# A change to a kernel

A Trainium2 kernel in raw Bass. Each change is traced through the code before it is run; then its result is given, and at the end why.

## The inputs

The reference program's inputs, by name, type and shape:

~~~text
x: float32 [2, 1024, 256]
ctx_1024: float32 [2, 77, 256]
g_xattn: float32 [1]
g_ffn: float32 [1]
L0_xattn_Wq: float32 [256, 256]
L0_xattn_bq: float32 [256]
L0_xattn_Wk: float32 [256, 256]
L0_xattn_bk: float32 [256]
L0_xattn_Wv: float32 [256, 256]
L0_xattn_bv: float32 [256]
L0_xattn_Wo: float32 [256, 256]
L0_xattn_bo: float32 [256]
L0_ffn_router_w: float32 [8, 256]
L0_ffn_w1: float32 [8, 256, 1024]
L0_ffn_b1: float32 [8, 1024]
L0_ffn_w2: float32 [8, 1024, 256]
L0_ffn_b2: float32 [8, 256]
~~~

## The kernel

This version passes the check below.

~~~python
from contextlib import ExitStack
import numpy as np
import concourse.bass as bass
from concourse import mybir
ALU = mybir.AluOpType
ACT = mybir.ActivationFunctionType
F32 = mybir.dt.float32
BF16 = mybir.dt.bfloat16
FP16 = mybir.dt.float16
I32 = mybir.dt.int32
U32 = mybir.dt.uint32
AX_X = mybir.AxisListType.X
P = 128
B = 2
T = 1024
N = B * T
D = 256
DH = D // P
H = 16
HD = D // H
HH = H // DH
L = 77
E = 8
F = 1024
FT = F // P
CAP = -(-3 * N // (2 * E))
CT = CAP // P
NCH = N // P
CB = T // P
KT = -(-HH * L // P)
KW = KT * P
W = DH * KW
NT = DH * KT
EPS = 1e-5
PIECES = ((0, 4), (4, NT))
COARSE = 4
FINE = 2
GENERAL = 32
LIMIT = 1e-10
GUESS = (0.0497, -0.1, 0.22)
C_ID = 0
C_TRI = C_ID + P
C_ONE = C_TRI + P
C_HEAD = C_ONE + P
C_IND = C_HEAD + HH
C_IOTA = C_IND + NT * H
C_REV = C_IOTA + E
C_BASE = C_REV + E
C_ROW = C_BASE + E
C_ALL = C_ROW + 1
def constants():
    c = np.zeros((P, C_ALL), np.float32)
    neg = np.zeros((2 * H, W), np.float32)
    r = np.arange(P)
    c[:, C_ID:C_ID + P] = np.eye(P)
    c[:, C_TRI:C_TRI + P] = r[:, None] < r[None, :]
    c[:, C_ONE:C_ONE + P] = 1
    c[:, C_HEAD:C_HEAD + HH] = r[:, None] // HD == np.arange(HH)
    hk = np.arange(KW)
    head = np.where(hk < HH * L, hk // L, -1)
    sel = (np.arange(L)[:, None] == np.where(head >= 0, hk % L, -1)).astype(np.float32)
    for g in range(DH):
        hg = np.where(head >= 0, head + g * HH, -1)
        ind = hg.reshape(KT, P).T[:, :, None] == np.arange(H)
        c[:, C_IND + g * KT * H:C_IND + (g + 1) * KT * H] = ind.reshape(P, KT * H)
        neg[:, g * KW:(g + 1) * KW] = np.where(hg[None, :] == np.arange(2 * H)[:, None] % H, -1, 0)
    c[:, C_IOTA:C_IOTA + E] = np.arange(E)
    c[:, C_REV:C_REV + E] = E - np.arange(E)
    c[:, C_BASE:C_BASE + E] = np.arange(E) * CAP
    c[:, C_ROW] = E * CAP + r
    return {"cst": c, "sel": sel, "neg": neg}
class Link:
    def __init__(self, eng, sem):
        self.eng, self.sem, self.n, self.base = eng, sem, 0, 0
    def at(self, base):
        self.base, self.n = base, 0
    def __call__(self, ins):
        self.n += 1
        ins.then_inc(self.sem, 1)
        self.eng.wait_ge(self.sem, self.base + self.n)
def flamingo_layer(nc, x_d, ctx_d, gx_d, gf_d, wq_d, bq_d, wk_d, bk_d, wv_d, bv_d, wo_d, bo_d,
                   rw_d, w1_d, b1_d, w2_d, b2_d, cst_d, sel_d, neg_d, out_d):
    with ExitStack() as ctx:
        def sb(name, shape, dt=F32):
            return ctx.enter_context(nc.sbuf_tensor(name, shape, dt))
        def psum(name, shape, dt=F32):
            return ctx.enter_context(nc.psum_tensor(name, shape, dt))
        def sem(name):
            return ctx.enter_context(nc.semaphore(name))
        def sems(name, n=B):
            return [sem(f"{name}{i}") for i in range(n)]
        cst = sb("cst", [P, C_ALL])
        ident = cst[:, C_ID:C_ID + P]
        identb = sb("identb", [P, P], BF16)
        trib = sb("trib", [P, P], BF16)
        onesb = sb("onesb", [P, P], BF16)
        ones_row = cst[0:1, C_ONE:C_ONE + P]
        ind32 = cst[:, C_IND:C_IND + NT * H].rearrange("p (t h) -> p t h", t=NT)
        indb = sb("indb", [P, NT, H], BF16)
        indh = sb("indh", [P, NT, H], FP16)
        negb = sb("negb", [P, W], BF16)
        nega = sb("nega", [P, W], BF16)
        wq = sb("wq", [P, DH, D])
        wk = sb("wk", [P, DH, D])
        wv = sb("wv", [P, DH, D])
        wo = sb("wo", [P, DH, D])
        rows = sb("rows", [8, P])
        bcol = sb("bcol", [P, 4])
        bqs = sb("bqs", [P, DH])
        bvr = sb("bvr", [1, D])
        bob = sb("bob", [P, D])
        gcol = sb("gcol", [P, 2])
        tg = sb("tg", [P, 2])
        eps = sb("eps", [P, 1])
        rw = sb("rw", [E, D])
        rwT = sb("rwT", [P, DH, E])
        b1r = sb("b1r", [E * FT, P])
        b1T = sb("b1T", [P, E * FT])
        cx = sb("cx", [L, B, D])
        cxT = sb("cxT", [P, B, DH, L])
        sel = sb("sel", [L, KW])
        neg32 = sb("neg32", [2 * H, W])
        vs = sb("vs", [L, B, D])
        kT = sb("kT", [P, B, DH, L])
        ksum = sb("ksum", [P, B * DH])
        KB = sb("KB", [P, B, W])
        VB = sb("VB", [P, B, NT, P])
        x = sb("x", [P, NCH, D])
        x1 = sb("x1", [P, NCH, D])
        stats = sb("stats", [P, NCH, 6])
        mv = sb("mv", [P, NCH, 2])
        sd = sb("sd", [P, NCH])
        rs = sb("rs", [P, NCH])
        xn = sb("xn", [P, B, D])
        xnT = sb("xnT", [P, B, DH, P])
        qT = sb("qT", [P, DH, N])
        r16 = sb("r16", [P, B, W], BF16)
        msk = sb("msk", [P, B, W], BF16)
        rlo = sb("rlo", [P, B, W], FP16)
        r32 = sb("r32", [P, B, W])
        flag = sb("flag", [P, 2])
        flagi = sb("flagi", [1, 1], I32)
        off = sb("off", [P, B, H])
        cnt = sb("cnt", [P, B, H])
        step = sb("step", [P, B, H])
        rest = sb("rest", [P, B, H])
        parts = sb("parts", [P, B, 2 * H], BF16)
        partsT = sb("partsT", [P, B, P], BF16)
        oT = sb("oT", [P, B, DH, P])
        lg = sb("lg", [P, NCH, E])
        lmax = sb("lmax", [P, NCH])
        oh = sb("oh", [P, NCH, E])
        ohb = sb("ohb", [P, NCH, E], BF16)
        t3 = sb("t3", [P, NCH, E])
        t2 = sb("t2", [P, NCH])
        pos = sb("pos", [P, NCH])
        base = sb("base", [P, NCH])
        kept = sb("kept", [P, NCH])
        gate = sb("gate", [P, NCH])
        dstf = sb("dstf", [P, NCH])
        dsti = sb("dsti", [P, NCH], I32)
        srci = sb("srci", [P, NCH], I32)
        w1 = sb("w1", [P, 2, DH, F])
        w2 = sb("w2", [P, 2, FT, D])
        b2b = sb("b2b", [P, 2, D])
        bufr = sb("bufr", [P, 2, CT, D])
        bufT = sb("bufT", [P, 2, DH, CAP])
        hT = sb("hT", [P, FT, CAP])
        eo = sb("eo", [P, 2, CT, D])
        yg = qT[:].rearrange("p g n -> p (g n)").rearrange("p (c d) -> p c d", c=NCH)
        buf_d = nc.dram_tensor("dispatch_rows", [E * CAP + P, D], F32).ap()
        eo_d = nc.dram_tensor("expert_rows", [E * CAP, D], F32).ap()
        S = [psum(f"S{s}", [P, 3 * 512]) for s in range(B)]
        X = [psum(f"X{s}", [P, 512]) for s in range(B)]
        XT = [X[s][0:2 * H, 64:128].bitcast(BF16) for s in range(B)]
        s_cst = sem("s_cst")
        s_x = sems("s_x", 4)
        s_wk = sem("s_wk")
        s_w = sem("s_w")
        s_sel = sem("s_sel")
        s_neg = sem("s_neg")
        s_kb = sem("s_kb")
        s_small = sem("s_small")
        s_ctx = sem("s_ctx")
        s_zero = sem("s_zero")
        s_zsrc = sem("s_zsrc")
        s_vl = sem("s_vl")
        s_al = sem("s_al")
        s_vs = sem("s_vs")
        s_tg = sem("s_tg")
        s_xb = sem("s_xb")
        s_bob = sem("s_bob")
        s_smT = sem("s_smT")
        s_smc = sem("s_smc")
        s_cxT = sem("s_cxT")
        s_cxc = sem("s_cxc")
        s_kp = sem("s_kp")
        s_kc = sem("s_kc")
        s_vp = sem("s_vp")
        s_sp = sem("s_sp")
        s_vc = sem("s_vc")
        s_sd = sem("s_sd")
        s_var = sem("s_var")
        s_xn = sems("s_xn")
        s_xt = sems("s_xt")
        s_xc = sems("s_xc")
        s_qp = sems("s_qp")
        s_qc = sems("s_qc")
        s_n2 = sems("s_n2")
        s_n2p = sems("s_n2p")
        s_n2t = sems("s_n2t")
        s_n2c = sems("s_n2c")
        s_lgp = sems("s_lgp")
        s_lgc = sems("s_lgc")
        s_ohb = sem("s_ohb")
        s_pos = sem("s_pos")
        s_sh = sem("s_sh")
        s_ex = sem("s_ex")
        s_idx = sem("s_idx")
        s_disp = sem("s_disp")
        s_w1 = sems("s_w1")
        s_w2 = sems("s_w2")
        s_b2 = sems("s_b2")
        s_buf = sems("s_buf")
        s_bt = sem("s_bt")
        s_btc = sem("s_btc")
        s_h = sem("s_h")
        s_ge = sem("s_ge")
        s_eo = sem("s_eo")
        s_flp = sem("s_flp")
        s_fls = sem("s_fls")
        s_flag = sem("s_flag")
        s_eoc = sem("s_eoc")
        s_eod = sems("s_eod")
        s_yg = sems("s_yg", 4)
        s_fin = sem("s_fin")
        s_out = sem("s_out")
        class Attention:
            def __init__(self, name, steps):
                self.general, self.steps = name == "g", steps
                self.score = sems(name + "_score")
                self.relu = sems(name + "_relu")
                self.mask = sems(name + "_mask")
                self.sum = sems(name + "_sum")
                self.step = sems(name + "_step")
                self.stT = sems(name + "_stT")
                self.stc = sems(name + "_stc")
                self.fin = sems(name + "_fin")
                self.res = sems(name + "_res")
                self.o = sems(name + "_o")
                self.oc = sems(name + "_oc")
                self.y = sems(name + "_y")
                self.x1 = sems(name + "_x1")
                self.st = sem(name + "_st")
                self.link = sem(name + "_link")
                self.SC = 2 * (steps + 1)
                self.MK = 2 * (steps - (not self.general))
                self.SM = steps + 1
            def masked(self, k):
                return self.general or k > 0
            def fine(self, k):
                return self.general or k >= COARSE
            def rows(self, k):
                return 2 * H if self.fine(k) else H
            def masks(self, k):
                return 2 * k if self.general else 2 * (k - 1)
            def loop(self, eng, body):
                if self.general:
                    with eng.Fori(0, self.steps) as k:
                        body(k)
                else:
                    for k in range(self.steps):
                        body(k)
        first = Attention("a", COARSE + FINE)
        general = Attention("g", GENERAL)
        def unless_converged(eng):
            eng.wait_ge(s_flag, 1)
            return eng.If(eng.value_load(flagi[0:1, 0:1], min_val=0, max_val=1) > 0)
        block = ctx.enter_context(nc.Block())
        halves = lambda w: w.rearrange("(k p) n -> p k n", p=P)
        one = lambda ap, n: ap.rearrange("(a n) -> a n", a=1)
        @block.sync
        def _(sp):
            for s in range(2):
                sp.sem_inc(s_eod[s], 16)
            x_v = x_d.rearrange("(c p) d -> p c d", p=P)
            sp.dma_start(cst[:], cst_d).then_inc(s_cst, 16)
            sp.dma_start(wk[:], halves(wk_d)).then_inc(s_wk, 16)
            for k in range(4):
                sp.dma_start(x[:, 4 * k:4 * k + 4, :], x_v[:, 4 * k:4 * k + 4, :]).then_inc(s_x[k], 16)
            sp.dma_start(wq[:], halves(wq_d)).then_inc(s_w, 16)
            sp.dma_start(wo[:], halves(wo_d)).then_inc(s_w, 16)
            sp.wait_ge(s_zsrc, 1)
            half = CAP * E // 2
            for k in range(2):
                sp.dma_start(buf_d[k * half:(k + 1) * half, :].rearrange("(p r) d -> p (r d)", p=P),
                             x1[:, 0:half // P, :].rearrange("p c d -> p (c d)")).then_inc(s_zero, 16)
            def load_w1(e, s):
                sp.dma_start(w1[:, s], w1_d[bass.ds(e, 1)].rearrange("a (k p) f -> p (a k) f", p=P)).then_inc(s_w1[s], 16)
            def load_w2(e, s):
                sp.dma_start(w2[:, s], w2_d[bass.ds(e, 1)].rearrange("a (k p) d -> p (a k) d", p=P)).then_inc(s_w2[s], 16)
                sp.dma_start(b2b[:, s, :], b2_d[bass.ds(e, 1), :].to_broadcast([P, D])).then_inc(s_b2[s], 16)
            def load_rows(e, s):
                sp.dma_start(bufr[:, s], buf_d[bass.ds(e * CAP, CAP), :].rearrange("(c p) d -> p c d", p=P)).then_inc(s_buf[s], 16)
            for s in range(2):
                load_w1(s, s)
                load_w2(s, s)
            sp.wait_ge(s_disp, 16 * NCH)
            for s in range(2):
                load_rows(s, s)
            def store(e, s):
                sp.wait_ge(s_eoc, CT * (e + 2))
                sp.dma_start(eo_d[bass.ds(e * CAP, CAP), :].rearrange("(c p) d -> p c d", p=P), eo[:, s]).then_inc(s_eod[s], 16)
            with sp.Fori(0, E // 2 - 1) as i:
                for s in range(2):
                    e = 2 * i + s
                    sp.wait_ge(s_bt, e + 1)
                    load_rows(e + 2, s)
                    sp.wait_ge(s_h, FT * (e + 1))
                    load_w1(e + 2, s)
                    store(e, s)
                    load_w2(e + 2, s)
            for s in range(2):
                store(E - 2 + s, s)
            for k in range(4):
                sp.wait_ge(s_fin, 4 * (k + 1))
                sp.dma_start(out_d.rearrange("(c p) d -> p c d", p=P)[:, 4 * k:4 * k + 4, :],
                             x1[:, 4 * k:4 * k + 4, :]).then_inc(s_out, 16)
            sp.wait_ge(s_out, 64)
        @block.gpsimd
        def _(gp):
            nc.gpsimd.memset(KB[:], 0.0).then_inc(s_kb, 1)
            nc.gpsimd.memset(x1[:, 0:CAP * E // 2 // P, :], 0.0).then_inc(s_zsrc, 1)
            gp.wait_ge(s_bob, 1)
            with gp.Fori(0, CB) as i:
                for s in range(B):
                    c = i + CB * s
                    gp.wait_ge(s_xn[s], i + 1)
                    nc.gpsimd.tensor_tensor(x[:, bass.ds(c, 1), :], x[:, bass.ds(c, 1), :], bob[:].unsqueeze(1), ALU.add).then_inc(s_xb, 1)
            gp.wait_ge(s_zero, 32)
            for s in range(B):
                gp.wait_ge(s_n2p[s], CB + 1)
            gp.wait_ge(s_idx, 1)
            for c in range(NCH):
                gp.indirect_dma_start(out=buf_d, out_offset=bass.IndirectOffsetOnAxis(ap=dsti[:, c:c + 1], axis=0),
                                      in_=x[:, c, :], in_offset=None).then_inc(s_disp, 16)
            for s in range(2):
                gp.wait_ge(s_eod[s], 16 * (E // 2 + 1))
            for c in range(NCH):
                gp.indirect_dma_start(out=yg[:, c, :], out_offset=None, in_=eo_d,
                                      in_offset=bass.IndirectOffsetOnAxis(ap=srci[:, c:c + 1], axis=0)).then_inc(s_yg[c // 4], 16)
        @block.scalar
        def _(act):
            for s in range(B):
                act.sem_inc(s_qc[s], 1)
                act.sem_inc(s_n2p[s], 1)
                for q in (first, general):
                    act.sem_inc(q.relu[s], q.SC)
            act.sem_inc(s_ge, FT)
            act.dma_start(cx[:], ctx_d.rearrange("b l d -> l b d")).then_inc(s_ctx, 16)
            for dst, src in ((rows[0:2, :], bq_d.rearrange("(g p) -> g p", p=P)),
                             (rows[2:4, :], bk_d.rearrange("(g p) -> g p", p=P)),
                             (rw[:], rw_d),
                             (b1r[:], b1_d.rearrange("e (f p) -> (e f) p", p=P)),
                             (bvr[:], one(bv_d, D)),
                             (gcol[:, 0:1], one(gx_d, 1).to_broadcast([P, 1])),
                             (gcol[:, 1:2], one(gf_d, 1).to_broadcast([P, 1])),
                             (bob[:], one(bo_d, D).to_broadcast([P, D]))):
                act.dma_start(dst, src).then_inc(s_small, 16)
            act.dma_start(wv[:], halves(wv_d)).then_inc(s_w, 16)
            act.dma_start(sel[:], sel_d).then_inc(s_sel, 16)
            act.dma_start(neg32[:], neg_d).then_inc(s_neg, 16)
            act.wait_ge(s_cxT, 1)
            nc.scalar.copy(cxT[:].rearrange("p b k l -> p (b k l)"), X[1][:, 0:B * DH * L]).then_inc(s_cxc, 1)
            act.wait_ge(s_small, 16 * 8)
            nc.scalar.activation(tg[:], gcol[:], ACT.Tanh).then_inc(s_tg, 1)
            act.wait_ge(s_vp, 1)
            nc.scalar.copy(vs[:].rearrange("l b d -> l (b d)"), S[1][0:L, 0:B * D]).then_inc(s_vs, 1)
            act.wait_ge(s_var, 1)
            nc.scalar.activation(sd[:], mv[:, :, 1], ACT.Sqrt, bias=eps[:, 0:1]).then_inc(s_sd, 1)
            def turned_input(i, s):
                act.wait_ge(s_xt[s], i + 2)
                nc.scalar.copy(xnT[:, s].rearrange("p k t -> p (k t)"), X[s][:, 0:D]).then_inc(s_xc[s], 1)
            def queries(i, s):
                act.wait_ge(s_qp[s], i + 1)
                nc.scalar.activation(qT[:, 0, bass.ds(i * P + T * s, P)], S[s][:, 0:P], ACT.Identity,
                                     bias=bqs[:, 0:1], scale=HD ** -0.5)
                nc.scalar.activation(qT[:, 1, bass.ds(i * P + T * s, P)], S[s][:, P:2 * P], ACT.Identity,
                                     bias=bqs[:, 1:2], scale=HD ** -0.5).then_inc(s_qc[s], 1)
            for s in range(B):
                turned_input(0, s)
            with act.Fori(0, CB - 1) as i:
                for s in range(B):
                    queries(i, s)
                    turned_input(i + 1, s)
            for s in range(B):
                queries(CB - 1, s)
            def attend(q):
                def relu(i, s, k, out):
                    for n, (a, b) in enumerate(PIECES):
                        act.wait_ge(q.score[s], q.SC * i + 2 * k + n + 1)
                        nc.scalar.activation(out[:, s, a * P:b * P], S[s][:, a * P:b * P], ACT.Relu).then_inc(q.relu[s], 1)
                with act.Fori(0, CB) as i:
                    def step(k):
                        for s in range(B):
                            relu(i, s, k, r16)
                    q.loop(act, step)
                    for s in range(B):
                        relu(i, s, q.steps, r32)
                    for s in range(B):
                        act.wait_ge(q.o[s], i + 1)
                        nc.scalar.copy(oT[:, s].rearrange("p g t -> p (g t)"), S[s][:, 512:512 + D]).then_inc(q.oc[s], 1)
            attend(first)
            with unless_converged(act):
                attend(general)
            act.wait_ge(s_var, 2)
            nc.scalar.activation(sd[:], mv[:, :, 1], ACT.Sqrt, bias=eps[:, 0:1]).then_inc(s_sd, 1)
            with act.Fori(0, CB) as i:
                for s in range(B):
                    act.wait_ge(s_n2t[s], i + 2)
                    nc.scalar.copy(xnT[:, s].rearrange("p k t -> p (k t)"), X[s][:, 0:D]).then_inc(s_n2c[s], 1)
                    act.wait_ge(s_n2[s], i + 1)
                    nc.scalar.copy(x[:, bass.ds(i + CB * s, 1), :], xn[:, s:s + 1, :]).then_inc(s_n2p[s], 1)
            act.wait_ge(s_sh, 1)
            nc.scalar.activation(t3[:].rearrange("p c e -> p (c e)"), t3[:].rearrange("p c e -> p (c e)"), ACT.Exp).then_inc(s_ex, 1)
            with act.Fori(0, E) as e:
                for f in range(FT):
                    act.wait_ge(s_h, FT * e + f + 1)
                    nc.scalar.activation(hT[:, f, :], S[0][:, (f % 2) * 512:(f % 2) * 512 + CAP], ACT.Gelu,
                                         bias=b1T[:, bass.ds(FT * e + f, 1)]).then_inc(s_ge, 1)
        @block.vector
        def _(dve):
            for s in range(B):
                dve.sem_inc(s_lgc[s], 1)
                for q in (first, general):
                    dve.sem_inc(q.x1[s], 1)
                    dve.sem_inc(q.res[s], 1)
            dve.sem_inc(s_btc, DH)
            dve.sem_inc(s_eoc, CT)
            link = Link(dve, s_vl)
            nc.vector.memset(eps[:], EPS)
            nc.vector.memset(off[:], 0.0)
            nc.vector.memset(nega[:], 0.0)
            nc.vector.memset(negb[:], 0.0)
            link(nc.vector.memset(partsT[:], 0.0))
            dve.wait_ge(s_cst, 16)
            nc.vector.tensor_copy(identb[:], ident)
            nc.vector.tensor_copy(trib[:], cst[:, C_TRI:C_TRI + P])
            nc.vector.tensor_copy(onesb[:], cst[:, C_ONE:C_ONE + P])
            nc.vector.tensor_copy(indb[:], ind32)
            link(nc.vector.tensor_copy(indh[:], ind32))
            def norm_scales():
                for c in range(NCH):
                    ins = nc.vector.bn_aggr(mv[:, c, :], stats[:, c, :])
                ins.then_inc(s_var, 1)
            for k in range(4):
                dve.wait_ge(s_x[k], 16)
                for c in range(4 * k, 4 * k + 4):
                    ins = nc.vector.bn_stats(stats[:, c, :], x[:, c, :])
            link(ins)
            norm_scales()
            dve.wait_ge(s_smT, 1)
            nc.vector.tensor_copy(bcol[:], X[0][:, 0:4])
            nc.vector.tensor_copy(rwT[:].rearrange("p k e -> p (k e)"), X[0][:, 8:8 + DH * E])
            link(nc.vector.tensor_copy(b1T[:], X[0][:, 64:64 + E * FT]))
            nc.vector.tensor_scalar(bqs[:], bcol[:, 0:DH], HD ** -0.5, None, ALU.mult).then_inc(s_smc, 1)
            dve.wait_ge(s_kp, 1)
            for n in range(B * DH):
                b, g = divmod(n, DH)
                ins = nc.vector.tensor_scalar(kT[:, b, g, :], S[0][:, n * P:n * P + L], bcol[:, DH + g:DH + g + 1], None,
                                              ALU.add, ALU.add, accum_out=ksum[:, n:n + 1])
            link(ins)
            link(nc.vector.tensor_scalar(ksum[:], ksum[:], 1.0 / L, None, ALU.mult))
            for n in range(B * DH):
                b, g = divmod(n, DH)
                ins = nc.vector.tensor_scalar(kT[:, b, g, :], kT[:, b, g, :], ksum[:, n:n + 1], None, ALU.subtract)
            ins.then_inc(s_kc, 1)
            dve.wait_ge(s_kc, 1)
            dve.wait_ge(s_kb, 1)
            for n in range(B * DH):
                b, g = divmod(n, DH)
                nc.vector.tensor_tensor(KB[:, b, g * KW:g * KW + HH * L].rearrange("p (h l) -> p h l", h=HH),
                                        kT[:, b, g, :].unsqueeze(1).to_broadcast([P, HH, L]),
                                        cst[:, C_HEAD:C_HEAD + HH].unsqueeze(2).to_broadcast([P, HH, L]), ALU.mult)
            for g in range(DH):
                dve.wait_ge(s_sp, g + 1)
                for b in range(B):
                    ins = nc.vector.tensor_tensor(
                        VB[:, b, g * KT:(g + 1) * KT, :].rearrange("p t (h d) -> p t h d", d=HD),
                        S[g][:, 0:KT * D].rearrange("p (t b h d) -> p t b h d", b=B, d=HD, h=HH)[:, :, b],
                        ind32[:, g * KT:(g + 1) * KT, g * HH:(g + 1) * HH].unsqueeze(3).to_broadcast([P, KT, HH, HD]), ALU.mult)
            ins.then_inc(s_vc, 1)
            dve.wait_ge(s_tg, 1)
            nc.vector.tensor_scalar(bob[:], bob[:], tg[:, 0:1], None, ALU.mult).then_inc(s_bob, 1)
            dve.wait_ge(s_neg, 16)
            nc.vector.tensor_copy(negb[0:2 * H, :], neg32[:])
            link(nc.vector.tensor_copy(nega[0:H, :], neg32[0:H, :]))
            dve.wait_ge(s_sd, 1)
            link(nc.vector.reciprocal(rs[:], sd[:]))
            with dve.Fori(0, CB) as i:
                for s in range(B):
                    c = i + CB * s
                    dve.wait_ge(s_xt[s], i + 1)
                    nc.vector.tensor_scalar(xn[:, s:s + 1, :], x[:, bass.ds(c, 1), :], mv[:, bass.ds(c, 1), 0:1].squeeze(2),
                                            rs[:, bass.ds(c, 1)], ALU.subtract, ALU.mult).then_inc(s_xn[s], 1)
            def attend(q):
                link = Link(dve, q.link)
                fine_links, coarse_links, guess_links, end_links = 3, 2, 1, 2
                per_chunk = B * (end_links + (q.steps * fine_links if q.general else
                                              guess_links + (COARSE - 1) * coarse_links + FINE * fine_links))
                def mask(i, s, k, n):
                    if not q.masked(k):
                        return
                    cols = slice(PIECES[n][0] * P, PIECES[n][1] * P)
                    dve.wait_ge(q.relu[s], q.SC * (i + 1) + 2 * k + n + 1)
                    ins = nc.vector.tensor_scalar(msk[:, s, cols], r16[:, s, cols], 0.0, None, ALU.is_gt)
                    if q.fine(k):
                        ins = nc.vector.scalar_tensor_tensor(rlo[:, s, cols], S[s][:, cols], 0.0, r16[:, s, cols],
                                                             ALU.max, ALU.subtract)
                    ins.then_inc(q.mask[s], 1)
                def newton(i, s, k, before):
                    link.at(per_chunk * i + before)
                    dve.wait_ge(q.sum[s], q.SM * i + k + 1)
                    total, count = X[s][:, 0:H], X[s][:, H:2 * H]
                    if not q.masked(k):
                        link(nc.vector.tensor_scalar(step[:, s, :], total, GUESS[0], GUESS[1], ALU.mult, ALU.add))
                        nc.vector.tensor_scalar(parts[:, s, 0:H], step[:, s, :], GUESS[2], None, ALU.min).then_inc(q.step[s], 1)
                    else:
                        link(nc.vector.tensor_scalar(cnt[:, s, :], count, 1.0, None, ALU.max))
                        link(nc.vector.reciprocal(cnt[:, s, :], cnt[:, s, :]))
                        if not q.fine(k):
                            nc.vector.scalar_tensor_tensor(parts[:, s, 0:H], total, -1.0, cnt[:, s, :],
                                                           ALU.add, ALU.mult).then_inc(q.step[s], 1)
                        else:
                            nc.vector.scalar_tensor_tensor(parts[:, s, 0:H], total, -1.0, cnt[:, s, :], ALU.add, ALU.mult)
                            link(nc.vector.scalar_tensor_tensor(step[:, s, :], total, -1.0, cnt[:, s, :], ALU.add, ALU.mult))
                            nc.vector.tensor_tensor(parts[:, s, H:2 * H], step[:, s, :], parts[:, s, 0:H],
                                                    ALU.subtract).then_inc(q.step[s], 1)
                    return link.n
                def turned(i, s, k):
                    dve.wait_ge(q.stT[s], q.steps * i + k + 1)
                    nc.vector.tensor_copy(partsT[0:q.rows(k), s, :], XT[s][0:q.rows(k), :]).then_inc(q.stc[s], 1)
                with dve.Fori(0, CB) as i:
                    if q.general:
                        with dve.Fori(0, q.steps) as k:
                            for s in range(B):
                                mask(i, s, k, 0)
                                mask(i, s, k, 1)
                                assert newton(i, s, k, B * fine_links * k + fine_links * s) == fine_links
                                turned(i, s, k)
                        before = B * fine_links * q.steps
                    else:
                        before = 0
                        for k in range(q.steps):
                            for s in range(B):
                                mask(i, s, k, 1)
                                before += newton(i, s, k, before)
                                if (s, k) != (B - 1, q.steps - 1):
                                    mask(i, 1 - s, k + s, 0)
                                turned(i, s, k)
                    link.at(per_chunk * i + before)
                    for s in range(B):
                        dve.wait_ge(q.relu[s], q.SC * (i + 2))
                        nc.vector.tensor_copy(r16[:, s, :], r32[:, s, :]).then_inc(q.fin[s], 1)
                    for s in range(B):
                        dve.wait_ge(q.fin[s], 2 * i + 1)
                        nc.vector.tensor_tensor(rlo[:, s, :], r32[:, s, :], r16[:, s, :], ALU.subtract).then_inc(q.fin[s], 1)
                    for s in range(B):
                        c = i + CB * s
                        dve.wait_ge(q.y[s], i + 1)
                        if not q.general:
                            dve.wait_ge(s_xb, B * i + s + 1)
                        nc.vector.scalar_tensor_tensor(x1[:, bass.ds(c, 1), :], S[s][:, 1024:1024 + D].unsqueeze(1), tg[:, 0:1],
                                                       x[:, bass.ds(c, 1), :], ALU.mult, ALU.add).then_inc(q.x1[s], 1)
                    for s in range(B):
                        dve.wait_ge(q.sum[s], q.SM * (i + 1))
                        nc.vector.tensor_scalar(step[:, s, :], X[s][:, 0:H], -1.0, None, ALU.add).then_inc(q.res[s], 1)
                    for s in range(B):
                        c = i + CB * s
                        dve.wait_ge(q.x1[s], i + 2)
                        nc.vector.bn_stats(stats[:, bass.ds(c, 1), :].squeeze(1), x1[:, bass.ds(c, 1), :].squeeze(1)).then_inc(q.st, 1)
                    for s in range(B):
                        dve.wait_ge(q.res[s], i + 2)
                        link(nc.vector.tensor_tensor(rest[:, s, :], step[:, s, :], step[:, s, :], ALU.mult))
                        link(nc.vector.tensor_tensor(off[:, s, :], off[:, s, :], rest[:, s, :], ALU.max))
                    assert q.general or link.n + before == per_chunk
                dve.wait_ge(q.st, NCH)
            dve.wait_ge(s_zero, 32)
            attend(first)
            link(nc.vector.tensor_reduce(out=flag[:, 0:1], in_=off[:].rearrange("p b h -> p (b h)"), axis=AX_X, op=ALU.max))
            nc.vector.tensor_scalar(flag[:, 1:2], flag[:, 0:1], LIMIT, None, ALU.is_gt).then_inc(s_flp, 1)
            dve.wait_ge(s_fls, 1)
            nc.vector.tensor_scalar(flagi[:], X[0][0:1, 0:1], 1.0, None, ALU.min).then_inc(s_flag, 1)
            with unless_converged(dve):
                attend(general)
            norm_scales()
            dve.wait_ge(s_sd, 2)
            link(nc.vector.reciprocal(rs[:], sd[:]))
            def norm(i, s):
                c = i + CB * s
                dve.wait_ge(s_n2t[s], i + 1)
                dve.wait_ge(s_n2p[s], i + 1)
                nc.vector.tensor_scalar(xn[:, s:s + 1, :], x1[:, bass.ds(c, 1), :], mv[:, bass.ds(c, 1), 0:1].squeeze(2),
                                        rs[:, bass.ds(c, 1)], ALU.subtract, ALU.mult).then_inc(s_n2[s], 1)
            def logits(i, s):
                dve.wait_ge(s_lgp[s], i + 1)
                nc.vector.tensor_copy(lg[:, bass.ds(i + CB * s, 1), :], S[s][:, 0:E].unsqueeze(1)).then_inc(s_lgc[s], 1)
            for s in range(B):
                norm(0, s)
            with dve.Fori(0, CB - 1) as i:
                for s in range(B):
                    norm(i + 1, s)
                    logits(i, s)
            for s in range(B):
                logits(CB - 1, s)
            for s in range(B):
                dve.wait_ge(s_lgc[s], CB + 1)
            wide = lambda ap: ap.unsqueeze(2).to_broadcast([P, NCH, E])
            each = lambda c: cst[:, c:c + E].unsqueeze(1).to_broadcast([P, NCH, E])
            link(nc.vector.tensor_reduce(out=lmax[:], in_=lg[:], axis=AX_X, op=ALU.max))
            nc.vector.tensor_tensor(t3[:], lg[:], wide(lmax[:]), ALU.subtract).then_inc(s_sh, 1)
            link(nc.vector.tensor_tensor(oh[:], lg[:], wide(lmax[:]), ALU.is_equal))
            link(nc.vector.tensor_tensor(oh[:], oh[:], each(C_REV), ALU.mult))
            link(nc.vector.tensor_reduce(out=t2[:], in_=oh[:], axis=AX_X, op=ALU.max))
            link(nc.vector.tensor_tensor(oh[:], wide(t2[:]), each(C_REV), ALU.is_equal))
            nc.vector.tensor_copy(ohb[:], oh[:]).then_inc(s_ohb, 1)
            dve.wait_ge(s_ex, 1)
            link(nc.vector.tensor_reduce(out=t2[:], in_=t3[:], axis=AX_X, op=ALU.add))
            link(nc.vector.reciprocal(gate[:], t2[:]))
            link(nc.vector.tensor_scalar(gate[:], gate[:], tg[:, 1:2], None, ALU.mult))
            link(nc.vector.tensor_tensor(t3[:], oh[:], each(C_BASE), ALU.mult))
            link(nc.vector.tensor_reduce(out=base[:], in_=t3[:], axis=AX_X, op=ALU.add))
            dve.wait_ge(s_pos, 1)
            link(nc.vector.tensor_tensor(t3[:], X[0][:, 0:NCH * E].rearrange("p (c e) -> p c e", e=E), oh[:], ALU.mult))
            link(nc.vector.tensor_reduce(out=pos[:], in_=t3[:], axis=AX_X, op=ALU.add))
            link(nc.vector.tensor_scalar(kept[:], pos[:], float(CAP), None, ALU.is_lt))
            link(nc.vector.tensor_tensor(gate[:], gate[:], kept[:], ALU.mult))
            link(nc.vector.tensor_tensor(dstf[:], base[:], pos[:], ALU.add))
            link(nc.vector.tensor_scalar(dstf[:], dstf[:], cst[:, C_ROW:C_ROW + 1], None, ALU.subtract))
            link(nc.vector.tensor_tensor(dstf[:], dstf[:], kept[:], ALU.mult))
            link(nc.vector.tensor_scalar(dsti[:], dstf[:], cst[:, C_ROW:C_ROW + 1], None, ALU.add))
            link(nc.vector.tensor_scalar(pos[:], pos[:], float(CAP - 1), None, ALU.min))
            nc.vector.tensor_tensor(srci[:], base[:], pos[:], ALU.add).then_inc(s_idx, 1)
            with dve.Fori(0, E // 2) as i:
                for s in range(2):
                    e = 2 * i + s
                    dve.wait_ge(s_bt, e + 1)
                    for k in range(DH):
                        nc.vector.tensor_copy(bufT[:, s, k, :], X[k][:, 0:CAP]).then_inc(s_btc, 1)
                    dve.wait_ge(s_b2[s], 16 * i + 16)
                    dve.wait_ge(s_eod[s], 16 * (i + 1))
                    for t in range(CT):
                        dve.wait_ge(s_eo, CT * e + t + 1)
                        nc.vector.tensor_tensor(eo[:, s, t, :], S[1][:, 512 * t:512 * t + D], b2b[:, s, :], ALU.add).then_inc(s_eoc, 1)
            for k in range(4):
                dve.wait_ge(s_yg[k], 64)
                for c in range(4 * k, 4 * k + 4):
                    nc.vector.scalar_tensor_tensor(x1[:, c, :], yg[:, c, :], gate[:, c:c + 1], x1[:, c, :],
                                                   ALU.mult, ALU.add).then_inc(s_fin, 1)
        @block.tensor
        def _(pe):
            mm = nc.tensor.matmul
            def acc(out, lhsT, rhs, first):
                return mm(out, lhsT, rhs, start=first, stop=True, skip_group_check=True)
            for s in range(B):
                pe.sem_inc(s_xt[s], 1)
                pe.sem_inc(s_n2t[s], 1)
            pe.wait_ge(s_cst, 16)
            pe.wait_ge(s_ctx, 16)
            for b in range(B):
                for k in range(DH):
                    n = b * DH + k
                    last = nc.tensor.transpose(X[1][:, n * L:(n + 1) * L], cx[:, b, k * P:(k + 1) * P], ident[0:L, 0:L])
            last.then_inc(s_cxT, 1)
            pe.wait_ge(s_small, 16 * 8)
            nc.tensor.transpose(X[0][:, 0:4], rows[0:4, :], ident[0:4, 0:4])
            for k in range(DH):
                nc.tensor.transpose(X[0][:, 8 + k * E:8 + (k + 1) * E], rw[:, k * P:(k + 1) * P], ident[0:E, 0:E])
            nc.tensor.transpose(X[0][:, 64:64 + E * FT], b1r[:], ident[0:E * FT, 0:E * FT]).then_inc(s_smT, 1)
            pe.wait_ge(s_cxc, 1)
            pe.wait_ge(s_wk, 16)
            for n in range(B * DH):
                b, g = divmod(n, DH)
                for k in range(DH):
                    last = mm(S[0][:, n * P:n * P + L], wk[:, k, g * P:(g + 1) * P], cxT[:, b, k, :], start=k == 0, stop=k == DH - 1)
            last.then_inc(s_kp, 1)
            pe.wait_ge(s_w, 48)
            for b in range(B):
                out = S[1][0:L, b * D:(b + 1) * D]
                for k in range(DH):
                    mm(out, cxT[:, b, k, :], wv[:, k, :], start=k == 0, stop=False)
                last = mm(out, ones_row[:, 0:L], bvr[:], start=False, stop=True)
            last.then_inc(s_vp, 1)
            pe.wait_ge(s_kc, 1)
            pe.wait_ge(s_vs, 1)
            pe.wait_ge(s_sel, 16)
            for g in range(DH):
                for t in range(KT):
                    last = mm(S[g][:, t * D:(t + 1) * D].rearrange("p (b c) -> p b c", b=B), sel[:, t * P:(t + 1) * P],
                              vs[:, :, g * P:(g + 1) * P], start=True, stop=True)
                last.then_inc(s_sp, 1)
            pe.wait_ge(s_smc, 1)
            pe.wait_ge(s_vc, 1)
            def turn_input(i, s):
                pe.wait_ge(s_xn[s], i + 1)
                for k in range(DH):
                    last = nc.tensor.transpose(X[s][:, k * P:(k + 1) * P], xn[:, s, k * P:(k + 1) * P], ident)
                last.then_inc(s_xt[s], 1)
            def queries(i, s):
                pe.wait_ge(s_xc[s], i + 1)
                pe.wait_ge(s_qc[s], i + 1)
                for g in range(DH):
                    for k in range(DH):
                        last = mm(S[s][:, g * P:(g + 1) * P], wq[:, k, g * P:(g + 1) * P], xnT[:, s, k, :],
                                  start=k == 0, stop=k == DH - 1)
                last.then_inc(s_qp[s], 1)
            for s in range(B):
                turn_input(0, s)
            with pe.Fori(0, CB - 1) as i:
                for s in range(B):
                    queries(i, s)
                    turn_input(i + 1, s)
            for s in range(B):
                queries(CB - 1, s)
            for s in range(B):
                pe.wait_ge(s_qc[s], CB + 1)
            def attend(q):
                def scores(i, s):
                    pe.wait_ge(q.relu[s], q.SC * (i + 1))
                    pe.wait_ge(q.x1[s], i + 1)
                    for a, b in PIECES:
                        for t in range(a, b):
                            last = acc(S[s][:, t * P:(t + 1) * P], KB[:, s, t * P:(t + 1) * P],
                                       qT[:, t // KT, bass.ds(i * P + T * s, P)], t % 4 == 0)
                        last.then_inc(q.score[s], 1)
                def add(out, s, part, ind, n, first=False):
                    for t in range(*PIECES[n]):
                        last = acc(out, part[:, s, t * P:(t + 1) * P], ind[:, t, :], first and t == 0)
                    return last
                def sums(i, s, k):
                    if q.general or k == 0:
                        pe.wait_ge(q.res[s], i + 1)
                    for n in range(2):
                        pe.wait_ge(q.relu[s], q.SC * (i + 1) + 2 * k + n + 1)
                        last = add(X[s][:, 0:H], s, r16, indb, n, n == 0)
                        if q.masked(k):
                            pe.wait_ge(q.mask[s], q.MK * i + q.masks(k) + n + 1)
                            last = add(X[s][:, H:2 * H], s, msk, indb, n)
                        if q.fine(k):
                            last = add(X[s][:, 0:H], s, rlo, indh, n)
                    last.then_inc(q.sum[s], 1)
                def result_sums(i, s):
                    pe.wait_ge(q.fin[s], 2 * i + 2)
                    for n in range(2):
                        add(X[s][:, 0:H], s, r16, indb, n, n == 0)
                        last = add(X[s][:, 0:H], s, rlo, indh, n)
                    last.then_inc(q.sum[s], 1)
                def turn(i, s, k):
                    pe.wait_ge(q.step[s], q.steps * i + k + 1)
                    nc.tensor.transpose(XT[s][0:q.rows(k), :], parts[:, s, 0:q.rows(k)], identb[:]).then_inc(q.stT[s], 1)
                def move(i, s, k):
                    neg = negb if q.fine(k) else nega
                    pe.wait_ge(q.stc[s], q.steps * i + k + 1)
                    for a, b in PIECES:
                        for t in range(a, b):
                            last = acc(S[s][:, t * P:(t + 1) * P], neg[:, t * P:(t + 1) * P], partsT[:, s, :], False)
                        last.then_inc(q.score[s], 1)
                def keep_warm(s, n):
                    for _ in range(n):
                        mm(X[s][:, 128:512], identb[:], negb[:, 0:512 - 128], start=True, stop=True)
                with pe.Fori(0, CB) as i:
                    for s in range(B):
                        scores(i, s)
                    def step(k):
                        sums(i, 0, k)
                        keep_warm(1, 0)
                        turn(i, 0, k)
                        sums(i, 1, k)
                        move(i, 0, k)
                        keep_warm(0, 0)
                        turn(i, 1, k)
                        move(i, 1, k)
                    q.loop(pe, step)
                    for s in range(B):
                        pe.wait_ge(q.relu[s], q.SC * (i + 2))
                        for t in range(NT):
                            g = t // KT
                            last = acc(S[s][:, 512 + g * P:512 + (g + 1) * P], VB[:, s, t, :], r32[:, s, t * P:(t + 1) * P], t == 0)
                        last.then_inc(q.o[s], 1)
                    for s in range(B):
                        result_sums(i, s)
                    for s in range(B):
                        pe.wait_ge(q.oc[s], i + 1)
                        for g in range(DH):
                            last = mm(S[s][:, 1024:1024 + D], oT[:, s, g, :], wo[:, g, :], start=g == 0, stop=g == DH - 1)
                        last.then_inc(q.y[s], 1)
                for s in range(B):
                    pe.wait_ge(q.x1[s], CB + 1)
                    pe.wait_ge(q.res[s], CB + 1)
            attend(first)
            pe.wait_ge(s_flp, 1)
            mm(X[0][:, 0:1], cst[:, C_ONE:C_ONE + P], flag[:, 1:2], start=True, stop=True).then_inc(s_fls, 1)
            with unless_converged(pe):
                attend(general)
            def turn_normed(i, s):
                pe.wait_ge(s_n2[s], i + 1)
                for k in range(DH):
                    last = nc.tensor.transpose(X[s][:, k * P:(k + 1) * P], xn[:, s, k * P:(k + 1) * P], ident)
                last.then_inc(s_n2t[s], 1)
            def logits(i, s):
                pe.wait_ge(s_n2c[s], i + 1)
                pe.wait_ge(s_lgc[s], i + 1)
                for k in range(DH):
                    last = mm(S[s][:, 0:E], xnT[:, s, k, :], rwT[:, k, :], start=k == 0, stop=k == DH - 1)
                last.then_inc(s_lgp[s], 1)
            for s in range(B):
                turn_normed(0, s)
            with pe.Fori(0, CB - 1) as i:
                for s in range(B):
                    logits(i, s)
                    turn_normed(i + 1, s)
            for s in range(B):
                logits(CB - 1, s)
            pe.wait_ge(s_ohb, 1)
            for s in range(B):
                pe.wait_ge(s_lgc[s], CB + 1)
            acc(X[0][:, 0:NCH * E], trib[:], ohb[:].rearrange("p c e -> p (c e)"), True)
            for c in range(1, NCH):
                last = acc(X[0][:, c * E:NCH * E].rearrange("p (c e) -> p c e", e=E), onesb[:],
                           ohb[:, c - 1:c, :].to_broadcast([P, NCH - c, E]), False)
            last.then_inc(s_pos, 1)
            pe.wait_ge(s_idx, 1)
            def turn_rows(i, s):
                pe.wait_ge(s_buf[s], 16 * i + 16)
                pe.wait_ge(s_btc, DH * (2 * i + s + 1))
                for k in range(DH):
                    for t in range(CT):
                        last = nc.tensor.transpose(X[k][:, t * P:(t + 1) * P], bufr[:, s, t, k * P:(k + 1) * P], ident)
                last.then_inc(s_bt, 1)
            def up(i, s, f):
                e = 2 * i + s
                if f == 0:
                    pe.wait_ge(s_w1[s], 16 * i + 16)
                    pe.wait_ge(s_btc, DH * (e + 2))
                if f >= 2:
                    pe.wait_ge(s_ge, FT * (e + 1) + f - 1)
                else:
                    pe.wait_ge(s_ge, FT * (e + 1))
                for k in range(DH):
                    last = mm(S[0][:, (f % 2) * 512:(f % 2) * 512 + CAP], w1[:, s, k, f * P:(f + 1) * P], bufT[:, s, k, :],
                              start=k == 0, stop=k == DH - 1)
                last.then_inc(s_h, 1)
            def down(i, s, f):
                e = 2 * i + s
                if f == 0:
                    pe.wait_ge(s_w2[s], 16 * i + 16)
                    pe.wait_ge(s_eoc, CT * (e + 1))
                pe.wait_ge(s_ge, FT * (e + 1) + f + 1)
                for t in range(CT):
                    last = mm(S[1][:, 512 * t:512 * t + D], hT[:, f, t * P:(t + 1) * P], w2[:, s, f, :],
                              start=f == 0, stop=f == FT - 1)
                    if f == FT - 1:
                        last.then_inc(s_eo, 1)
            def expert(i, s, more):
                up(i, s, 0)
                for f in range(1, FT):
                    up(i, s, f)
                    down(i, s, f - 1)
                if more:
                    turn_rows(i + s, 1 - s)
                down(i, s, FT - 1)
            turn_rows(0, 0)
            with pe.Fori(0, E // 2 - 1) as i:
                for s in range(2):
                    expert(i, s, True)
            expert(E // 2 - 1, 0, True)
            expert(E // 2 - 1, 1, False)
_INPUTS = {
    "x": "x", "ctx_1024": "ctx", "g_xattn": "gx", "g_ffn": "gf",
    "L0_xattn_Wq": "wq", "L0_xattn_bq": "bq", "L0_xattn_Wk": "wk", "L0_xattn_bk": "bk",
    "L0_xattn_Wv": "wv", "L0_xattn_bv": "bv", "L0_xattn_Wo": "wo", "L0_xattn_bo": "bo",
    "L0_ffn_router_w": "rw", "L0_ffn_w1": "w1", "L0_ffn_b1": "b1", "L0_ffn_w2": "w2", "L0_ffn_b2": "b2",
}
def kernel(**inputs):
    import concourse.bacc as bacc
    from concourse.bass_utils import run_bass_kernel_spmd
    nc = bacc.Bacc("TRN2", target_bir_lowering=False, num_devices=1)
    arrays, args = {}, []
    for name, short in _INPUTS.items():
        a = np.ascontiguousarray(inputs[name])
        if name == "x":
            a = a.reshape(N, D)
        arrays[f"{short}_dram"] = a
    for name, a in constants().items():
        arrays[f"{name}_dram"] = a
    for name, a in arrays.items():
        args.append(nc.dram_tensor(name, a.shape, mybir.dt.from_np(a.dtype), kind="ExternalInput").ap())
    args.append(nc.dram_tensor("out_dram", (N, D), F32, kind="ExternalOutput").ap())
    flamingo_layer(nc, *args)
    r = run_bass_kernel_spmd(nc, [arrays], core_ids=[0])
    return r.results[0]["out_dram"].reshape(B, T, D)
~~~

## The check

Each version is built for the chip and then run in the instruction-level simulator with its race detector on. The run must end, and the outputs must be finite and agree with the reference within bounds. A version can fail by a data race, a semaphore race, a deadlock, NaN or inf, wrong values, a read of memory that it has not written, or a refusal by the build. The simulator fills memory that was never written with NaN and refuses most reads of bytes that still belong to an earlier tile. The race detector takes semaphore waits and drains, with what follows from them, as order. Queue order serves between TensorE's matmuls and transposes, except in the row-tile case below; on another engine it does not order a compute instruction's write after an earlier compute instruction's read, whatever the distance. It also counts as data races, when nothing orders them, two engines on one PSUM bank and 32-partition quadrant, reads included; two matmuls from different row tiles of one tiling mode into one bank and quadrant; and two Pool instructions in which different Q7 cores both read or both write the same 16 partitions, the cores being counted from each operand's start partition. A wait on an engine's compute instruction covers its earlier compute instructions. Most reads of SBUF or PSUM bytes last written under another tensor's name are refused, padding included.

## Change 1, to the kernel above

~~~diff
--- before.py
+++ after.py
@@ -773,11 +773,11 @@
                         scores(i, s)
                     def step(k):
                         sums(i, 0, k)
-                        keep_warm(1, 0)
+                        keep_warm(1, 2)
                         turn(i, 0, k)
                         sums(i, 1, k)
                         move(i, 0, k)
-                        keep_warm(0, 0)
+                        keep_warm(0, 1)
                         turn(i, 1, k)
                         move(i, 1, k)
                     q.loop(pe, step)
~~~

### Trace

1. One hunk, in the TensorE `step(k)` of `attend`.
- `keep_warm(1, 0)` becomes `keep_warm(1, 2)`: two matmuls into `X[1][:, 128:512]`, issued between `sums(i, 0, k)` and `turn(i, 0, k)`.
- `keep_warm(0, 0)` becomes `keep_warm(0, 1)`: one matmul into `X[0][:, 128:512]`, issued between `move(i, 0, k)` and `turn(i, 1, k)`.
- Both read `identb` and `negb[:, 0:384]` and carry `start=True`. No semaphore is waited on or incremented.

2. Operands. `range(0)` never ran the body before, so the line is new code. `identb[:]` is [128,128] bf16, `negb[:, 0:384]` is [128,384] bf16 (W = 2·640 = 1280). The output is 384 fp32 columns in one bank, on all four quadrants. The shapes are legal. `identb` and `negb` are written on VectorE before the `tensor_scalar` that increments `s_xn`, and `turn_input` waits on `s_xn[s]`, which covers both.

3. Contents of `X[s]`, one 2 KiB bank: `total` in columns 0:16, `count` in 16:32, `XT[s]` in columns 64:128 of partitions 0:32. The new writes, 128:512, overlap none of these bytes. They share the bank, so two questions remain: written-bits, and another engine on the same bank and quadrant.

4. Written-bits. The Trainium skill, "PSUM — Partial Sum Buffer", states that a first matmul clears the bits, not the data, of the whole bank on the quadrants it writes. Is a group open in the bank at that point? `sums(i, s, k)` opens with `first and t == 0` and finishes before the function returns. The TensorE order per step is sums0, warm X[1], turn0, sums1, move0, warm X[0], turn1, move1. No warm matmul falls inside a `sums`. The count group (`first=False`) depends on the clear made by its own `sums`, which still follows any warm matmul. Values are unaffected.

5. `keep_warm(0, 1)` against VectorE readers of `X[0]` in step k. `newton(i, 0, k)` reads `X[0][:, 0:32]`, and `turned(i, 0, k)` reads `XT[0]` with `.then_inc(q.stc[s], 1)`. `move(i, 0, k)` executes `pe.wait_ge(q.stc[0], q.steps*i + k + 1)`: value 1 at i=0, k=0, value 22 at i=3, k=3, value 48 at i=7, k=5. This covers `turned` and the earlier `newton`. The next VectorE read is `newton(i, 0, k+1)`, behind `q.sum[0]`, incremented by a later matmul; matmuls complete in program order per the same skill page. After k=5 the reader waits for `q.SM*(i+1)` from `result_sums`. This write is ordered on both sides.

6. `keep_warm(1, 2)` at k ≥ 1. The preceding `move(i, 1, k-1)` waited on `q.stc[1] >= q.steps*i + k`, covering `turned(i, 1, k-1)` and `newton(i, 1, k-1)`. The next reader, `newton(i, 1, k)`, waits on `q.sum[1]` from `sums(i, 1, k)`, issued after the warm matmuls. Steps 1 to 5 close on those two waits.

7. `keep_warm(1, 2)` at i=0, k=0. The last foreign access to `X[1]` is ScalarE's `turned_input(7, 1)` copy, with `s_xc[1]` reaching 8. TensorE's `queries(7, 1)` waits for `s_xc[1] >= 8`, so that copy is finished.

8. `keep_warm(1, 2)` at i=1, k=0. The last reader of `X[1]` in chunk 0 is `tensor_scalar(step[:, s, :], X[s][:, 0:H], -1.0, ...).then_inc(q.res[s], 1)` for s=1, on all 128 partitions. It takes `res[1]` from the preset 1 to 2. VectorE's tail order is x1[0], x1[1], res[0], res[1]. Does any TensorE wait before the warm matmuls cover res[1]?
- `scores(1, s)`: `q.x1[s] >= 2` covers instructions issued before the res reads. `q.relu[s] >= 28` is ScalarE's `r32` relu of chunk 0, also earlier.
- `sums(1, 0, 0)`: `q.res[0] >= 2` covers the s=0 read and what precedes it, not the s=1 read behind it.
- `q.relu[0] >= 29, 30`: ScalarE waited on `q.score[0]` from `scores(1, 0)`, which carries no more than the x1 waits.
- The mask wait is absent: `masked(0)` is false for `first`, so nothing from VectorE's chunk 1 is awaited.
- `q.res[1] >= 2` is waited only in `sums(1, 1, 0)`, which comes after `keep_warm(1, 2)` and `turn(1, 0, 0)`.

So the matmul write to bank `X[1]` and the VectorE read of `X[1][:, 0:16]` have no order between them. The same gap exists at i=4 (`res[1] >= 5`) and i=7 (`res[1] >= 8`). The columns are disjoint, but the check counts two engines on one bank and quadrant as a race.

9. The general pass. At k=0 `sums(i, 0, 0)` waits on `q.mask[0]`, incremented by VectorE after the previous chunk's res reads, so the gap is closed there. Its first chunk follows `pe.wait_ge(q.res[s], CB + 1)`.

10. Later phases. Columns 128:384 of `X[s]` are overwritten by transposes before ScalarE or VectorE read them, columns 384:512 are not read, and the position matmul opens with `True`. No semaphore count changes, so no deadlock or semaphore race arises.

11. Weighing. One fault stands: step 8, at chunk i=1, k=0 of `attend(first)`, which always runs. In time the VectorE read probably ends before the matmul, so values likely stay right. The missing order is structural on every schedule, and the detector goes by waits. The residual doubt is whether it flags the bank conflict without overlap in time. The version is expected to fail with a PSUM bank data race on `X[1]`.

Verdict before the run: it fails with a data race (chance of passing: 14 in 100).

### Result

The version failed with a data race.

~~~text
PsumBankConflict: PSUM bank conflict (core 0): PE WRITE(X1) and the earlier DVE READ(X1) both use PSUM bank 7, partitions 0-31, and nothing orders them: the earlier instruction is DVE instruction #173 and engine PE is only synchronized with DVE instructions through #172.
Prior Instruction I-1122 : DVE TensorScalarPtr wait:S[a_sum1]>=R[DVE_tmp_1117] out=[dt.float32@step_set+16:[[32, 128], [1, 16]]] in=[dt.float32@X1_set:[[512, 128], [1, 16]], -1] op0=AluOpType.add reverse0=False op1=AluOpType.bypass reverse1=False apply_transpose=False is_tensor_scalar_addr=False is_scalar_tensor_tensor=False is_tensor_tensor_scan=False negate_second_output=False  update:S[a_res1]++1
Current Instruction I-1748 :  PE Matmult out=[dt.float32@X1_set+128:[[512, 128], [1, 384]]] in=[dt.bfloat16@negb_set:[[1280, 128], [1, 384]], dt.bfloat16@identb_set:[[128, 128], [1, 128]]] start_tensor_calc=True stop_tensor_calc=True tile_size=(128, 128) tile_position=(0, 0) 
~~~

## Trying a fix

Step 8 found this. The PE write is `keep_warm(1, 2)` into `X1` columns 128:512; DVE #173 is the `X1` read that updates `a_res1`. PE is synchronized only through #172, consistent with the `res[0]` wait; the `q.res[1]` wait must precede `keep_warm(1, 2)`.

~~~diff
--- before.py
+++ after.py
@@ -774,4 +774,6 @@
                     def step(k):
                         sums(i, 0, k)
+                        if q.general or k == 0:
+                            pe.wait_ge(q.res[1], i + 1)
                         keep_warm(1, 2)
                         turn(i, 0, k)
~~~

At chunk 1 the new wait asks for `q.res[1] >= 2`, the increment of the reported read. That read needs only `result_sums` of the previous chunk, already issued, so no cycle arises; the preset serves chunk 0. The next increment follows later TensorE work, and no count changes. Later steps close through `q.stc[1]`, and `keep_warm(0, 1)` follows the `q.stc[0]` wait. A second, hidden bank conflict is the remaining small risk. Chance of passing: 94 in 100.

The patched version passed the check.

The patched version passed, which confirms that the `q.res[1]` wait closes the reported pair; it was not run on a chip. The forecast's "needs only `result_sums`" is false: the read also stands behind the `q.y[s]` and `s_xb` waits, which earlier work serves, so no cycle arises. The patch cures the fault and keeps all three warm matmuls, giving up only their overlap with that read. In the general pass its wait adds no needed order.

## Why change 1 failed

The deciding rule is that two engines on one bank and quadrant need an order, even at disjoint columns. It comes from the check, and the Trainium skill, "PSUM — Partial Sum Buffer", agrees. Before the change the first write to `X[1]` in a chunk was that of `sums(i, 1, 0)`, which stands behind its own `res` wait.

On a chip an overlap would raise `PSUM_COLLISION` and could corrupt the read that feeds `off`. The scores and ScalarE relus lie in between, so overlap is unlikely, but no semaphore excludes it (not run).

The trace in hindsight. Step 8 decided it: `q.res[0] >= 2` stops one VectorE instruction short of the `res[1]` read. Its counts hold: SC = 14 gives 28, 29 and 30, and the `stc` values of step 5 are 1, 22 and 48. The result settles step 11's doubt: the detector reports the pair because "nothing orders them", and its message says nothing of overlap in time. Steps 4, 5 and 6 are consistent with the patched version's pass in the simulator, since the patch leaves the warm matmuls in place. Step 9 rests on the code alone, because the patch adds its wait in the general pass too.

To carry over. When a filler matmul is added into spare columns of a PSUM bank, find the last access by each other engine to that bank and quadrant, the previous loop trip's tail included. Check that a TensorE wait covering it is issued before the new matmul, not only before the bank's former first writer. The next access by another engine must in turn wait for the new matmul or a later one.
